# A change to a kernel

A Trainium2 kernel in raw Bass. Each change is traced through the code before it is run; then its result is given, and at the end why.

## The inputs

From the reference program:

~~~python
kernel_name = 'mk_decoder_preln_d2_seqx_r8_73dbb5'
~~~

The reference program's inputs, by name, type and shape:

~~~text
x: float32 [16, 56, 256]
ctx_2048: float32 [16, 1500, 256]
mask_BxSx4224_bf0: bool [16, 56, 528]
L0_attn_W_qkv: float32 [8192, 256]
L0_attn_W_z: float32 [4096, 256]
L0_attn_W_b: float32 [32, 256]
L0_attn_W_a: float32 [32, 256]
L0_attn_conv_w: float32 [8192, 4]
L0_attn_dt_bias: float32 [32]
L0_attn_A_log: float32 [32]
L0_attn_norm_w: float32 [128]
L0_attn_W_out: float32 [256, 4096]
L0_xattn_wq: float32 [256, 256]
L0_xattn_wk: float32 [256, 256]
L0_xattn_wv: float32 [256, 256]
L0_xattn_wo: float32 [256, 256]
L0_ffn_gate_w: float32 [8, 256]
L0_ffn_w1: float32 [8, 512, 256]
L0_ffn_w2: float32 [8, 256, 512]
L0_ffn_w3: float32 [8, 512, 256]
L1_attn_Wq: float32 [256, 256]
L1_attn_bq: float32 [256]
L1_attn_Wk: float32 [128, 256]
L1_attn_bk: float32 [128]
L1_attn_Wv: float32 [128, 256]
L1_attn_bv: float32 [128]
L1_attn_Wo: float32 [256, 256]
L1_attn_bo: float32 [256]
L1_attn_rand_matrix: float32 [8, 16]
L1_xattn_Wq: float32 [256, 2048]
L1_xattn_Wk: float32 [256, 512]
L1_xattn_Wv: float32 [256, 512]
L1_xattn_Wo: float32 [2048, 256]
L1_xattn_q_norm_w: float32 [128]
L1_xattn_k_norm_w: float32 [128]
L1_ffn_W_r: float32 [8, 256]
L1_ffn_b_r: float32 [8]
L1_ffn_W1: float32 [1024, 256]
L1_ffn_b1: float32 [1024]
L1_ffn_W2: float32 [256, 1024]
L1_ffn_b2: float32 [256]
L1_ffn_A1: float32 [8, 8, 256]
L1_ffn_B1: float32 [8, 1024, 8]
L1_ffn_A2: float32 [8, 8, 1024]
L1_ffn_B2: float32 [8, 256, 8]
~~~

## The kernel

This version passes the check below. Parts that the changes do not touch are left out, as marked.

~~~python
from collections import namedtuple
from contextlib import ExitStack
import numpy as np
import concourse.bass as bass
from concourse import mybir
F32 = mybir.dt.float32
F32R = mybir.dt.float32r
ALU = mybir.AluOpType
ACT = mybir.ActivationFunctionType
AX = mybir.AxisListType
BATCH, SEQ, HID = 16, 56, 256
PAIRS = BATCH // 2
PT = 2 * SEQ
TOK = BATCH * SEQ
HALF = TOK // 2
HPAIRS = PAIRS // 2
CC = HID // 128
BANK = 512
SPLIT_TERMS = ((0, 0), (0, 1), (1, 0))
NK, DK, NV, KC = 16, 128, 32, 4
VPK = NV // NK
GROUPS = 4
GK = NK // GROUPS
GV = GK * VPK
SYS = PAIRS * GV
UNITS = PAIRS * GV // 4
BLK = SEQ // 2
CTX, KT = 1500, 125
NKT = CTX // KT
# ... lines 30 to 35 stand in the diff
AF = AD // 2
QKH = AH + AHKV
XH, XKV, XD = 16, 4, 128
XG = XH // XKV
GDN_BATCHES = 3
class Shared:
    pass
def sb(nc, ctx, name, shape, dt=F32):
    return ctx.enter_context(nc.sbuf_tensor(f"{name}_sb", list(shape), dt))
def pb(nc, ctx, name, banks):
    return ctx.enter_context(nc.psum_tensor(name, [128, banks, BANK], F32))
# ... lines 47 to 50 left out
def sems(nc, ctx, tag, names, pairs="", slots=""):
    ctx.callback(nc.all_engine_barrier)
    found = [sem(nc, ctx, f"{tag}_{n}") for n in names.split()]
    found += [[sem(nc, ctx, f"{tag}_{n}{j}") for j in range(2)] for n in pairs.split()]
    found += [[sem(nc, ctx, f"{tag}_{n}{j}") for j in range(ContextValues.SLOTS)] for n in slots.split()]
    return namedtuple("Semaphores", f"{names} {pairs} {slots}")(*found)
def load_constants(nc, k, t):
    with ExitStack() as ctx:
        s = sems(nc, ctx, "init", "loaded filled")
        block = ctx.enter_context(nc.Block())
        @block.sync
        def _(sp):
            sp.dma_start(k.x[:], t["x"].rearrange("(p q) d -> q p d", q=PT)).then_inc(s.loaded, 16)
            sp.dma_start(k.ident[:], t["ident"]).then_inc(s.loaded, 16)
            sp.wait_ge(s.loaded, 32)
        @block.gpsimd
        def _(pool):
            nc.gpsimd.memset(k.ones[:], 1.0).then_inc(s.filled, 1)
            nc.gpsimd.memset(k.minus_half[:], -0.5).then_inc(s.filled, 1)
            nc.gpsimd.memset(k.half[:], 0.5).then_inc(s.filled, 1)
            nc.gpsimd.memset(k.eps6[:], 1e-6).then_inc(s.filled, 1)
            pool.wait_ge(s.filled, 4)
def store_result(nc, k, out):
    with ExitStack() as ctx:
        s = sems(nc, ctx, "end", "stored")
        block = ctx.enter_context(nc.Block())
        @block.sync
# ... lines 78 to 90 stand in the diff
        @block.sync
        def _(sp):
            for dst, src in loads:
                sp.dma_start(dst, src).then_inc(s.loaded, 16)
            for dst, src, landed in early:
                sp.dma_start(dst, src).then_inc(landed, 16)
            sp.wait_ge(s.loaded, 16 * len(loads))
        @block.vector
        def _(dve):
# ... lines 100 to 107 left out
            for p in range(PAIRS):
                nc.vector.tensor_scalar(xn[:, p, :], k.x[:, p, :], meanvar[:, p, 0:1], rstd[:, p:p + 1],
                                        ALU.subtract, ALU.mult).then_inc(s.xn_ready, 1)
            for b in (1, 3):
                dve.wait_ge(s.turned, b + 1)
                nc.vector.tensor_copy(k.xnT[:, b % CC, (b // CC) * HALF:(b // CC + 1) * HALF],
                                      ps[:, b, 0:HALF]).then_inc(s.copied, 1)
        @block.gpsimd
        def _(pool):
            pool.wait_ge(s.var_ready, 1)
            nc.gpsimd.tensor_tensor(rstd[:], vareps[:], k.minus_half[0:PT, 0:PAIRS], ALU.pow)\
                .then_inc(s.rstd_ready, 1)
        @block.tensor
        def _(pe):
            for b in range(4):
                pe.wait_ge(s.xn_ready, HPAIRS * (b // CC + 1))
                for p in range(HPAIRS):
                    last = nc.tensor.transpose(ps[:, b, p * PT:(p + 1) * PT],
                                               xn[:, (b // CC) * HPAIRS + p, (b % CC) * 128:(b % CC + 1) * 128],
                                               k.ident[0:PT, 0:PT])
                last.then_inc(s.turned, 1)
        @block.scalar
        def _(act):
            for b in (0, 2):
                act.wait_ge(s.turned, b + 1)
                nc.scalar.copy(k.xnT[:, b % CC, (b // CC) * HALF:(b // CC + 1) * HALF],
                               ps[:, b, 0:HALF]).then_inc(s.copied, 1)
def overlap_view(tensor, base, count, width):
    first = tensor[:, base, 0:width]
    return bass.AP(tensor=first.tensor, offset=first.offset, ap=[list(first.ap[0]), [1, count], [1, width]])
def gdn_gates(nc, k, t):
    with ExitStack() as ctx:
        wba = sb(nc, ctx, "gg_wba", [128, CC, 2 * NV])
        rows = sb(nc, ctx, "gg_rows", [PT, 2 * NV])
# ... lines 142 to 152 left out
        ps = pb(nc, ctx, "gg_ps", 1)
        s = sems(nc, ctx, "gg", "product expb onep a_ready absa expa lna rate dt_ready done")
        block = ctx.enter_context(nc.Block())
        psv = ps[0:PT, 0, :].rearrange("q (p n) -> q p n", p=PAIRS)
        @block.tensor
        def _(pe):
            for p in range(PAIRS):
                for c in range(CC):
                    last = nc.tensor.matmul(psv[:, p, :], k.xnT[:, c, p * PT:(p + 1) * PT], wba[:, c, :],
                                            start=(c == 0), stop=(c == CC - 1))
            last.then_inc(s.product, 1)
        @block.scalar
        def _(act):
            act.wait_ge(s.product, 1)
            nc.scalar.activation(exp_b[:], psv[:, :, 0:NV], ACT.Exp, scale=-1.0).then_inc(s.expb, 1)
            nc.scalar.activation(rate[:], rows[:, NV:2 * NV], ACT.Exp).then_inc(s.rate, 1)
            act.wait_ge(s.absa, 1)
            nc.scalar.activation(exp_a[:], absa[:], ACT.Exp, scale=-1.0).then_inc(s.expa, 1)
            act.wait_ge(s.expa, 1)
            nc.scalar.activation(ln_a[:], exp_a[:], ACT.Ln, bias=1.0).then_inc(s.lna, 1)
# ... lines 173 to 194 left out
def gdn_project(nc, k, t, grp, s, ctx):
    w = sb(nc, ctx, "gp_w", [128, 2, 4 * CC * 128 + 4 * KC])
    raw = sb(nc, ctx, "gp_raw", [128, 4, BATCH, KC - 1 + SEQ])
# ... lines 198 to 204 left out
    block = ctx.enter_context(nc.Block())
# ... lines 206 to 212 left out
    def _(sp):
        for h in range(GK):
            if h >= 2:
                sp.wait_ge(s.conv_done, 4 * (grp * GK + h - 1))
            sp.dma_start(w[:, h % 2, :], t["gdn_w"][grp * GK + h]).then_inc(s.w_in[h % 2], 16)
# ... lines 218 to 270 left out
    def _(act):
        for h in range(GK):
# ... lines 273 to 275 left out
            for q in range(8):
                tile, half = q // 2, q % 2
# ... lines 278 to 282 left out
                src = proj[:, q % 4, 0:HALF]
# ... lines 284 to 288 left out
    def _(dve):
        def convolve(h, n, tile):
            dve.wait_ge(s.evac, 8 * n + 2 * tile + 2)
            dst = conv[:, h % 2, tile, :].rearrange("c (b t) -> c b t", t=SEQ)
            for tap in range(KC - 1):
                if tap:
                    dve.wait_ge(s.conv_step, STEPS * n + 2 * tile + tap)
                done = s.conv_done if tap == KC - 2 else s.conv_step
# ... lines 297 to 353 left out
        self.nc, self.k, self.t, self.s, self.ps = nc, k, t, s, ps
        self.batch, self.before = batch, tiles_before
        self.w = sb(nc, ctx, f"{tag}_wv", [128, CC, XKV * XD])
        self.raw = sb(nc, ctx, f"{tag}_vraw", [128, self.SLOTS, CC, 256])
# ... lines 358 to 360 left out
    def load(self, act, y):
        if y >= self.SLOTS:
            act.wait_ge(self.s.v_ps, self.before + 2 * (y - self.SLOTS + 1))
        src = self.t["c_ctxT"][self.batch + y // (NKT // 2)]
        lo = y % (NKT // 2) * 2 * KT
        act.dma_start(self.raw[:, y % self.SLOTS], src[:, :, lo:lo + 256]).then_inc(self.s.v_raw[y % self.SLOTS], 16)
# ... lines 367 to 397 left out
    ps = pb(nc, ctx, "gv_ps", 4)
    ps_v = pb(nc, ctx, "gv_psv", 2)
    made = ContextValues(nc, k, t, s, ctx, "gv", ps_v, grp * GDN_BATCHES, grp * (GDN_BATCHES * NKT))
    block = ctx.enter_context(nc.Block())
    flat = lambda x: x.rearrange("m b r c -> m b (r c)")
# ... lines 403 to 424 left out
        for half in range(2):
# ... lines 426 to 430 left out
        for half in range(2):
# ... lines 432 to 435 left out
        for half in range(2):
# ... lines 437 to 452 left out
        ones = k.ones[0:2 * SYS, 0:2 * BLK].rearrange("m (b r) -> m b r", b=2)
# ... lines 454 to 530 left out
def gdn_output(nc, k, t, grp, s, ctx):
# ... lines 532 to 547 left out
    ps = pb(nc, ctx, "go_ps", 8)
    Y, R, W, O, T, OUT = (0, 1), (2, 3), 4, 5, 6, 7
    block = ctx.enter_context(nc.Block())
# ... lines 551 to 557 left out
    def _(sp):
        sp.dma_start(wo[:], t["gdn_wo"][grp]).then_inc(s.wo_in, 16)
# ... lines 560 to 710 left out
        k.after = sb(nc, ctx, "after", [PT, PT])
# ... lines 712 to 740 left out
def context_projections(nc, k, t):
    with ExitStack() as ctx:
# ... lines 743 to 747 left out
        ps = pb(nc, ctx, "cp_ps", 8)
        s = sems(nc, ctx, "cp", "product even odd padded")
        block = ctx.enter_context(nc.Block())
        @block.gpsimd
        def _(pool):
            nc.gpsimd.memset(k.qP[:, :, :, SEQ:], 0.0).then_inc(s.padded, 1)
            pool.wait_ge(s.padded, 1)
        @block.tensor
        def _(pe):
            for n in range(16):
                if n >= 8:
                    pe.wait_ge((s.even, s.odd)[n % 2], (n - 8) // 2 + 1)
                if n < 8:
                    w, f, half = (wq, wk)[n // 4], n // 2 % 2, n % 2
# ... lines 762 to 773 left out
        def evacuate(eng, n, copy, scaled):
            eng.wait_ge(s.product, n + 1)
            done = (s.even, s.odd)[n % 2]
            if n < 4:
                f, half = n // 2, n % 2
# ... lines 779 to 786 left out
        def _(act):
            for n in range(0, 16, 2):
                evacuate(act, n, nc.scalar.copy, nc.scalar.mul)
        @block.vector
        def _(dve):
            for n in range(1, 16, 2):
                evacuate(dve, n, nc.vector.tensor_copy, nc.vector.tensor_scalar_mul)
def context_softmax(nc, k, t):
    KEYS = CTX + SEQ
    SPAN = KEYS // 4
    NT = NKT + 1
    QT = 4
    LATER = PAIRS - 2
    with ExitStack() as ctx:
        prob = sb(nc, ctx, "cs_prob", [128, KEYS])
        pT = sb(nc, ctx, "cs_pT", [KT, NT, 128])
        negmax = sb(nc, ctx, "cs_negmax", [128, 2])
        total = sb(nc, ctx, "cs_total", [128, 2])
        rtotal = sb(nc, ctx, "cs_rtotal", [128, 2])
# ... lines 806 to 813 left out
        block = ctx.enter_context(nc.Block())
# ... lines 815 to 817 left out
        def _(sp):
            for p in range(2, PAIRS):
                loads = list(context_loads(k, t, p))
                sp.wait_ge(s.scored, p - 1)
                for dst, src, landed in loads[0:2]:
                    sp.dma_start(dst, src).then_inc(landed, 16)
                sp.wait_ge(s.pv, p - 1)
                for dst, src, landed in loads[2:4]:
                    sp.dma_start(dst, src).then_inc(landed, 16)
# ... lines 827 to 896 left out
        def copy_probs(eng, copy, p, r, copied):
            tiles = range(r * QT, min(r * QT + QT, NT))
# ... lines 899 to 917 left out
        def _(dve):
            for i in range(PAIRS + 2):
# ... lines 920 to 937 left out
                if old is not None:
                    j = old % 2
                    dve.wait_ge(s.exped, old + 1)
                    nc.vector.reciprocal(rtotal[:, j:j + 1], total[:, j:j + 1]).then_inc(s.rtotal, 1)
                    dve.wait_ge(s.rtotal, old + 1)
                    dve.wait_ge(s.pv, old + 1)
                    nc.vector.tensor_scalar_mul(o[:], ps_o[:, 0, 0:HID], rtotal[:, j:j + 1]).then_inc(s.o_ready, 1)
def add_projection(nc, k, tag, w, srcT, chunks, bias=None):
    with ExitStack() as ctx:
        ps = pb(nc, ctx, f"{tag}_ps", 8)
        s = sems(nc, ctx, tag, "product biased added")
        block = ctx.enter_context(nc.Block())
        @block.tensor
        def _(pe):
            for p in range(PAIRS):
                for c in range(chunks):
                    last = nc.tensor.matmul(ps[0:PT, p, 0:HID], srcT[:, c, p * PT:(p + 1) * PT], w[:, c, :],
                                            start=(c == 0), stop=(c == chunks - 1))
                last.then_inc(s.product, 1)
        @block.vector
        def _(dve):
            if bias is not None:
                nc.vector.tensor_tensor(k.x[:], k.x[:], bias.unsqueeze(1).broadcast_to([PT, PAIRS, HID]),
                                        ALU.add).then_inc(s.biased, 1)
                dve.wait_ge(s.biased, 1)
            for p in range(PAIRS):
                dve.wait_ge(s.product, p + 1)
                nc.vector.tensor_tensor(k.x[:, p, :], k.x[:, p, :], ps[0:PT, p, 0:HID], ALU.add)\
                    .then_inc(s.added, 1)
def context_attention(nc, k, t):
    with ExitStack() as ctx:
        k.qP = sb(nc, ctx, "ca_qP", [128, CC, BATCH, 64])
        k.knT = sb(nc, ctx, "ca_knT", [128, CC, TOK])
        k.vnew = sb(nc, ctx, "ca_vnew", [SEQ, BATCH, HID])
        k.wo = sb(nc, ctx, "ca_wo", [128, CC, HID])
        k.kvT = sb(nc, ctx, "ca_kvT", [128, 2, 2, CC, CTX])
        k.kv = sb(nc, ctx, "ca_kv", [128, 2, 2, NKT, HID])
        k.ca = sems(nc, ctx, "ca", "", pairs="t_in n_in")
# ... lines 976 to 982 stand in the diff
        earlier = sb(nc, ctx, f"{tag}_earlier", [PT, experts * experts])
        brow = sb(nc, ctx, f"{tag}_brow", [PT, experts]) if bias is not None else None
        logit = sb(nc, ctx, f"{tag}_logit", [PT, PAIRS, experts])
        top = sb(nc, ctx, f"{tag}_top", [PT, PAIRS])
        shifted = sb(nc, ctx, f"{tag}_shifted", [PT, PAIRS, experts])
        ex = sb(nc, ctx, f"{tag}_ex", [PT, PAIRS, experts])
        total = sb(nc, ctx, f"{tag}_total", [PT, PAIRS])
        rtotal = sb(nc, ctx, f"{tag}_rtotal", [PT, PAIRS])
        more = sb(nc, ctx, f"{tag}_more", [PT, N, experts])
        same = sb(nc, ctx, f"{tag}_same", [PT, N, experts])
        tie = sb(nc, ctx, f"{tag}_tie", [PT, N, experts])
        before = sb(nc, ctx, f"{tag}_before", [PT, N, experts])
# ... lines 995 to 1001 stand in the diff
        over_j = lambda x: x[:].unsqueeze(3).broadcast_to([PT, PAIRS, experts, experts])
        over_e = lambda x: x[:].unsqueeze(2).broadcast_to([PT, PAIRS, experts, experts])
        cube = lambda x: x[:].rearrange("q (p e) j -> q p e j", p=PAIRS)
        @block.sync
        def _(sp):
            for dst, src, loaded in loads:
                sp.dma_start(dst, src).then_inc(loaded, 16)
            if awaited is not None:
                sp.wait_ge(*awaited)
# ... lines 1011 to 1013 left out
        def _(pe):
            for p in range(PAIRS):
                for c in range(CC):
                    last = nc.tensor.matmul(ps[0:PT, 0, p * experts:(p + 1) * experts],
                                            k.xnT[:, c, p * PT:(p + 1) * PT], w[:, c, :],
                                            start=(c == 0), stop=(c == CC - 1))
            last.then_inc(s.product, 1)
        @block.scalar
        def _(act):
            if act_work is not None:
                act_work(act)
            act.wait_ge(s.chain, 3)
            nc.scalar.activation(ex[:], shifted[:], ACT.Exp).then_inc(s.ex, 1)
        @block.vector
        def _(dve):
            count = [0]
            def wait_all():
                dve.wait_ge(s.chain, count[0])
            def step(ins):
                ins.then_inc(s.chain, 1)
                count[0] += 1
            dve.wait_ge(s.product, 1)
            raw = ps[0:PT, 0, 0:N].rearrange("q (p e) -> q p e", p=PAIRS)
# ... lines 1037 to 1051 left out
            step(nc.vector.tensor_tensor(k.prob[:], ex[:], rtotal[:].unsqueeze(2)
                                         .broadcast_to([PT, PAIRS, experts]), ALU.mult))
            wait_all()
            step(nc.vector.tensor_tensor(cube(more), over_e(k.prob), over_j(k.prob), ALU.is_gt))
            step(nc.vector.tensor_tensor(cube(same), over_e(k.prob), over_j(k.prob), ALU.is_equal))
            wait_all()
            step(nc.vector.tensor_tensor(cube(tie), cube(same), earlier[:]
                                         .rearrange("q (e j) -> q e j", e=experts).unsqueeze(1)
                                         .broadcast_to([PT, PAIRS, experts, experts]), ALU.mult))
            wait_all()
# ... lines 1062 to 1226 stand in the diff
    PI = float(np.float32(np.pi))
    TWO_PI_HI = 6.28125
    TWO_PI_LO = 2 * np.pi - TWO_PI_HI
    with ExitStack() as ctx:
        w = sb(nc, ctx, "fp_w", [128, CC, 512])
        brow = sb(nc, ctx, "fp_brow", [PT, 512])
# ... lines 1233 to 1250 left out
        ps = pb(nc, ctx, "fp_ps", 8)
        made = ContextValues(nc, k, t, k.fv, ctx, "fp", ps[:, 2:4], GROUPS * GDN_BATCHES, 0)
        s = sems(nc, ctx, "fp", "loaded product biased chain ssqm norm rnorm turned copied feat argued ready sined")
        block = ctx.enter_context(nc.Block())
        by_pair = lambda x, p: x[:, p * QKH:(p + 1) * QKH, :].rearrange("q h d -> q (h d)")
        @block.sync
        def _(sp):
            for dst, name in ((k.wo, "f_wo"), (k.bo, "f_bo")):
                sp.dma_start(dst[:], t[name]).then_inc(s.loaded, 16)
            made.load_weights(sp)
            sp.wait_ge(s.loaded, 32)
# ... lines 1262 to 1309 left out
        def _(dve):
            count = [0]
            def step(ins):
                ins.then_inc(s.chain, 1)
                count[0] += 1
                dve.wait_ge(s.chain, count[0])
# ... lines 1316 to 1351 left out
def feature_mix(nc, k, t):
    QN, KN = AH * AD, AHKV * AD
    with ExitStack() as ctx:
# ... lines 1355 to 1359 left out
        ps = pb(nc, ctx, "fm_ps", 4)
        ps_v = pb(nc, ctx, "fm_psv", 2)
        FIRST = GROUPS * GDN_BATCHES + 1
# ... lines 1363 to 1365 left out
        block = ctx.enter_context(nc.Block())
# ... lines 1367 to 1389 left out
        def _(sp):
# ... lines 1391 to 1397 left out
            flat = k.scratch_f.rearrange("b h t d -> (b h t d)").rearrange("(p q n) -> q p n", q=PT, n=HID)
# ... lines 1399 to 1422 left out
def feature_attention(nc, k, t):
    with ExitStack() as ctx:
# ... lines 1425 to 1429 left out
        k.scratch_f = nc.dram_tensor("scratch_f", [BATCH, AH, SEQ, AD], F32, kind="Internal").ap()
# ... lines 1431 to 1441 left out
def grouped_queries(nc, k, t, pre):
    QUADS = PAIRS * XKV
    with ExitStack() as ctx:
        w = sb(nc, ctx, "gq_w", [128, CC, XH * XD])
        nw = sb(nc, ctx, "gq_nw", [128, 2])
        wraw = sb(nc, ctx, "gq_wraw", [128, CC, XKV * XD])
# ... lines 1448 to 1455 left out
        ps = pb(nc, ctx, "gq_ps", 4)
        pt = pb(nc, ctx, "gq_pt", 2)
        s = sems(nc, ctx, "gq", "product squared ssq mean rms normed turned weight copied")
        out = [sem(nc, ctx, f"gq_out{j}") for j in range(2)]
        block = ctx.enter_context(nc.Block())
# ... lines 1461 to 1546 left out
def grouped_softmax(nc, k, t, pre):
    HP = XH // 2
    TILES = [2, 2, 2, 2, 2, 2, 0, 0]
    FIRST = [sum(TILES[:h]) for h in range(HP + 1)]
    QT = 4
# ... lines 1552 to 1554 left out
    with ExitStack() as ctx:
# ... lines 1556 to 1568 left out
        prob = sb(nc, ctx, "gx_prob", [PT, 2, CTX])
        pT = sb(nc, ctx, "gx_pT", [KT, NKT, 2, PT])
        negmax = sb(nc, ctx, "gx_negmax", [PT, 2])
        total = sb(nc, ctx, "gx_total", [PT, 2])
        rtotal = sb(nc, ctx, "gx_rtotal", [PT, 2])
# ... lines 1574 to 1579 left out
        turned = [sem(nc, ctx, f"gx_turned{j}") for j in range(2)]
        copied = [sem(nc, ctx, f"gx_copied{j}") for j in range(2)]
        block = ctx.enter_context(nc.Block())
        quad = lambda x: x.rearrange("q (v n) -> q v n", v=4)
        TURNS = 2 * NKT + 2 * HP * ROUNDS
# ... lines 1585 to 1587 left out
            def turn(kind, e, x):
                nonlocal n
                tasks.append((kind, e, x, n % 2, n // 2))
                n += 1
# ... lines 1592 to 1611 left out
                        tasks.append(("split", e, tile // QT, None, None))
# ... lines 1613 to 1664 left out
            def load(n):
                sp.wait_ge(pre.split, 2 * n)
                sp.dma_start(k.raw[:], t["x_ctxT"][n]).then_inc(pre.raw_in, 16)
# ... lines 1668 to 1913 left out
        k.raw = sb(nc, ctx, "ga_raw", [128, CC, KS])
# ... lines 1915 to 1918 left out
def lora_slots(nc, k, a1):
    ER = E1 * R1
    with ExitStack() as ctx:
        chosen = sb(nc, ctx, "ls_chosen", [PT, 2, PAIRS, E1])
        z = sb(nc, ctx, "ls_z", [PT, 2, PAIRS, 128])
        ps = pb(nc, ctx, "ls_ps", 1)
        pt = pb(nc, ctx, "ls_pt", 4)
        s = sems(nc, ctx, "ls", "product onehot chosen weight scaled zeroed masked turned copied low summed")
        block = ctx.enter_context(nc.Block())
        psv = ps[0:PT, 0, :].rearrange("q (p n) -> q p n", p=PAIRS)
        @block.gpsimd
        def _(pool):
            nc.gpsimd.memset(z[:], 0.0).then_inc(s.zeroed, 1)
# ... lines 1932 to 1946 left out
        def _(act):
            for n in range(4):
                act.wait_ge(s.turned, n + 1)
                nc.scalar.copy(k.zs[:, 0, n // 2, (n % 2) * HALF:(n % 2 + 1) * HALF], pt[:, n, 0:HALF])\
                    .then_inc(s.copied, 1)
        @block.vector
        def _(dve):
# ... lines 1954 to 1973 left out
            for n in range(4):
                dve.wait_ge(s.copied, n + 1)
                cols = slice((n % 2) * HALF, (n % 2 + 1) * HALF)
                nc.vector.tensor_tensor(k.zs[:, 1, n // 2, cols], pt[:, n, 0:HALF], k.zs[:, 0, n // 2, cols],
                                        ALU.subtract).then_inc(s.low, 1)
def lora_mlp(nc, k, w1s, b1xs, b1, w2a2, b2x, b2):
    FT = F1 // 128
    ER = E1 * R1
    with ExitStack() as ctx:
# ... lines 1983 to 1986 left out
        up = pb(nc, ctx, "lm_up", 4)
        down = pb(nc, ctx, "lm_down", 2)
        pt = pb(nc, ctx, "lm_pt", 2)
        s = sems(nc, ctx, "lm", "upped differed based changed first_gelued gelued downed weighed parted zeroed summed turned copied last added")
        block = ctx.enter_context(nc.Block())
        N = 2 * FT
# ... lines 1993 to 1995 left out
        def _(pool):
            nc.gpsimd.memset(z2[:], 0.0).then_inc(s.zeroed, 1)
        @block.tensor
        def _(pe):
            for n in range(N):
                f, half = n // 2, n % 2
                cols = slice(half * HALF, (half + 1) * HALF)
                if n >= 2:
                    pe.wait_ge(s.based, n - 1)
                terms = [(w1s[:, a, c, f * 128:(f + 1) * 128], k.xs[:, b, c, cols])
# ... lines 2006 to 2040 left out
        def _(act):
            for n in range(N + 1):
                if n < N:
                    f, half = n // 2, n % 2
# ... lines 2045 to 2047 left out
                if n:
                    f, half = (n - 1) // 2, (n - 1) % 2
# ... lines 2050 to 2093 left out
def routed_lora(nc, k, t):
    with ExitStack() as ctx:
        k.t = t
        k.prob = sb(nc, ctx, "rl_prob", [PT, PAIRS, E1])
        k.rank = sb(nc, ctx, "rl_rank", [PT, PAIRS, E1])
        k.onehot = sb(nc, ctx, "rl_onehot", [PT, 2, PAIRS, E1])
        k.onehotw = sb(nc, ctx, "rl_onehotw", [PT, 2, PAIRS, E1])
        k.wchoice = sb(nc, ctx, "rl_wchoice", [PT, 2, PAIRS])
        k.wsum = sb(nc, ctx, "rl_wsum", [PT, PAIRS])
        k.zs = sb(nc, ctx, "rl_zs", [128, 2, 2, TOK], F32R)
        k.xs = sb(nc, ctx, "rl_xs", [128, 2, CC, TOK], F32R)
        ER, FT = E1 * R1, F1 // 128
        a1 = sb(nc, ctx, "rl_a1", [128, CC, ER])
        w1 = sb(nc, ctx, "rl_w1", [128, CC, F1])
# ... lines 2108 to 2115 left out
        operands = ((a1, "l_a1"), (w1, "l_w1"), (b1x, "l_b1x"), (b1, "l_b1"), (w2a2, "l_w2a2"), (b2x, "l_b2x"),
                    (b2, "l_b2"))
        to_split = ((k.xs, k.xnT), (w1s, w1), (b1xs, b1x))
        def high_parts(act):
            for parts, src in to_split:
                if src is w1:
                    act.wait_ge(s.loaded, 16 * len(operands))
                nc.scalar.copy(parts[:, 0], src[:]).then_inc(s.high, 1)
        def low_parts(pool):
            for n, (parts, src) in enumerate(to_split):
                pool.wait_ge(s.high, n + 1)
                nc.gpsimd.tensor_tensor(parts[:, 1], src[:], parts[:, 0], ALU.subtract).then_inc(s.low, 1)
            pool.wait_ge(s.low, len(to_split))
        route(nc, k, "r1", "ln5", t["r1_w"], t["r1_b"], loads=[(dst[:], t[name], s.loaded) for dst, name in operands],
              awaited=(s.loaded, 16 * len(operands)), pool_work=low_parts,
              act_work=high_parts)
# ... lines 2132 to 2137 left out
        k.xnT = sb(nc, ctx, "xnT", [128, CC, TOK])
        k.ident = sb(nc, ctx, "ident", [128, 128])
        k.ones = sb(nc, ctx, "ones", [128, 128])
        k.minus_half = sb(nc, ctx, "minus_half", [128, 48])
        k.eps6 = sb(nc, ctx, "eps6", [128, 32])
        k.half = sb(nc, ctx, "half", [128, 8])
# ... lines 2144 to 2150 left out
def lay_out(**inputs):
    a = {n: np.asarray(v) for n, v in inputs.items()}
    f = np.ascontiguousarray
    def chunked(w):
        return f(w.T.reshape(-1, 128, w.shape[0]).transpose(1, 0, 2))
    def rows(v, n):
# ... lines 2157 to 2162 left out
    for h in range(NK):
        r0 = [qd + h * DK, h * DK, 2 * qd + 2 * h * DK, 2 * qd + (2 * h + 1) * DK]
# ... lines 2165 to 2179 left out
    ctxT = np.zeros((BATCH, 128, CC, CTX + 6), np.float32)
    ctxT[..., 0:CTX] = a["ctx_2048"].reshape(BATCH, CTX, CC, 128).transpose(0, 3, 2, 1)
    o["c_ctxT"] = ctxT
    nat = np.zeros((BATCH, 128, NKT, HID), np.float32)
    nat[:, 0:KT] = a["ctx_2048"].reshape(BATCH, NKT, KT, HID).transpose(0, 2, 1, 3)
    o["c_ctx"] = nat
    for n in "qkvo":
        o[f"c_w{n}"] = chunked(a[f"L0_xattn_w{n}"])
    o["r0_w"] = chunked(a["L0_ffn_gate_w"])
# ... lines 2189 to 2195 stand in the diff
    o["f_wo"] = chunked(a["L1_attn_Wo"])
    o["f_bo"] = rows(a["L1_attn_bo"], PT)
    inv = (1.0 / np.float32(10000.0) ** (np.arange(0, AD, 2, dtype=np.float32) / AD)).astype(np.float32)
    ang = np.arange(SEQ, dtype=np.float32)[:, None] * inv[None, :]
    ang = np.concatenate([ang, ang], axis=1)
    sign = np.where(np.arange(AD) < AF, -1.0, 1.0).astype(np.float32)
    o["f_cos"] = f(np.tile(np.cos(ang), (2, 1)))
    o["f_sin"] = f(np.tile(np.sin(ang) * sign, (2, 1)))
# ... lines 2204 to 2235 left out
~~~

## The check

Each version is built for the chip and then run in the instruction-level simulator with its race detector on. The run must end, and the outputs must be finite and agree with the reference within bounds. A version can fail by a data race, a semaphore race, a deadlock, NaN or inf, wrong values, a read of memory that it has not written, or a refusal by the build. The simulator fills memory that was never written with NaN and refuses most reads of bytes that still belong to an earlier tile.

## Change 1, to the kernel above

~~~diff
--- before.py
+++ after.py
@@ -30,6 +30,8 @@
 KS = 500
 NKS = CTX // KS
 E0, F0 = 8, 512
+ECUTS = TOK // 128
+ETILES, WSLOTS = 2 * ECUTS + E0 - 1, 4
 E1, R1, F1 = 8, 8, 1024
 LSCALE = 2.0
 AH, AHKV, AD = 16, 8, 16
@@ -78,13 +80,13 @@
         def _(sp):
             sp.dma_start(out.rearrange("(p q) d -> q p d", q=PT), k.x[:]).then_inc(s.stored, 16)
             sp.wait_ge(s.stored, 16)
-def layernorm(nc, k, tag, loads, early=()):
+def layernorm(nc, k, tag, loads, early=(), keep=None):
     with ExitStack() as ctx:
         stats = sb(nc, ctx, f"{tag}_stats", [PT, PAIRS, 6])
         meanvar = sb(nc, ctx, f"{tag}_meanvar", [PT, PAIRS, 2])
         vareps = sb(nc, ctx, f"{tag}_vareps", [PT, PAIRS])
         rstd = sb(nc, ctx, f"{tag}_rstd", [PT, PAIRS])
-        xn = sb(nc, ctx, f"{tag}_xn", [PT, PAIRS, HID])
+        xn = keep if keep is not None else sb(nc, ctx, f"{tag}_xn", [PT, PAIRS, HID])
         ps = pb(nc, ctx, f"{tag}_ps", 4)
         s = sems(nc, ctx, tag, "loaded stats meanvar var_ready rstd_ready xn_ready turned copied")
         block = ctx.enter_context(nc.Block())
@@ -976,7 +978,7 @@
         context_projections(nc, k, t)
         context_softmax(nc, k, t)
 def route(nc, k, tag, norm_tag, weight, bias, experts=8, loads=(), awaited=None,
-          pool_work=None, act_work=None):
+          pool_work=None, act_work=None, keep=None):
     N = PAIRS * experts
     with ExitStack() as ctx:
         w = sb(nc, ctx, f"{tag}_w", [128, CC, experts])
@@ -995,7 +997,7 @@
         operands = [(w[:], weight), (earlier[:], k.t["earlier"])]
         if bias is not None:
             operands.append((brow[:], bias))
-        layernorm(nc, k, norm_tag, operands)
+        layernorm(nc, k, norm_tag, operands, keep=keep)
         ps = pb(nc, ctx, f"{tag}_ps", 1)
         s = sems(nc, ctx, tag, "product ex chain")
         block = ctx.enter_context(nc.Block())
@@ -1062,165 +1064,254 @@
             step(nc.vector.tensor_tensor(before[:], more[:], tie[:], ALU.add))
             wait_all()
             step(nc.vector.tensor_reduce(k.rank[:].rearrange("q p e -> q (p e)"), before[:], AX.X, ALU.add))
-def expert_weights(nc, k):
+def expert_slots(nc, k, t, s, plan):
+    CUTS, AT = plan[:, 128:128 + ECUTS], plan[:, 128 + ECUTS:128 + ECUTS + ETILES]
+    EARLIER = plan[:, 128 + ECUTS + ETILES:128 + ECUTS + ETILES + E0 * E0]
+    PART = plan[:, 128 + ECUTS + ETILES + E0 * E0:]
     with ExitStack() as ctx:
-        picked = sb(nc, ctx, "ew_picked", [PT, PAIRS, E0])
-        total = sb(nc, ctx, "ew_total", [PT, PAIRS])
-        rtotal = sb(nc, ctx, "ew_rtotal", [PT, PAIRS])
-        s = sems(nc, ctx, "ew", "picked total rtotal done")
+        picked = sb(nc, ctx, "es_picked", [PT, PAIRS + 1, E0])
+        onehot = sb(nc, ctx, "es_onehot", [PT, 2, PAIRS, E0])
+        over = sb(nc, ctx, "es_over", [128, E0, ECUTS])
+        tiles = sb(nc, ctx, "es_tiles", [128, E0])
+        before = sb(nc, ctx, "es_before", [128, E0, E0])
+        first = sb(nc, ctx, "es_first", [128, E0])
+        end = sb(nc, ctx, "es_end", [128, E0])
+        place = sb(nc, ctx, "es_place", [PT, PAIRS, E0])
+        chosen = sb(nc, ctx, "es_chosen", [PT, 2, PAIRS, E0])
+        slotf = sb(nc, ctx, "es_slotf", [PT, 2, PAIRS])
+        passed = sb(nc, ctx, "es_passed", [128, ETILES, E0])
+        expert = sb(nc, ctx, "es_expert", [128, ETILES])
+        rowf = sb(nc, ctx, "es_rowf", [128, ETILES])
+        weighed = sb(nc, ctx, "es_weighed", [PT, 2, PAIRS, E0])
+        wraw = sb(nc, ctx, "es_wraw", [PT, 2, PAIRS])
+        total = sb(nc, ctx, "es_total", [PT, PAIRS])
+        rtotal = sb(nc, ctx, "es_rtotal", [PT, PAIRS])
+        ps = pb(nc, ctx, "es_ps", 1)
+        count = ps[:, 0, 0:(PAIRS + 1) * E0].rearrange("q (p e) -> q p e", e=E0)
+        w_in = (s.w_in0, s.w_in1, s.w_in2, s.w_in3)
         block = ctx.enter_context(nc.Block())
+        @block.sync
+        def _(sp):
+            sp.wait_ge(s.cleared, 16)
+        @block.tensor
+        def _(pe):
+            pe.wait_ge(s.picked, 3)
+            nc.tensor.matmul(count, plan[0:PT, 0:128], picked[:], start=True, stop=False)
+            for p in range(PAIRS):
+                last = nc.tensor.matmul(count[:, p + 1:, :], k.ones[0:PT, :],
+                                        picked[:, p, :].unsqueeze(1).broadcast_to([PT, PAIRS - p, E0]),
+                                        start=False, stop=(p == PAIRS - 1))
+            last.then_inc(s.counted, 1)
         @block.vector
         def _(dve):
-            nc.vector.scalar_tensor_tensor(out=picked[:], in0=k.rank[:], scalar=1.5, in1=k.prob[:],
-                                           op0=ALU.is_lt, op1=ALU.mult).then_inc(s.picked, 1)
-            dve.wait_ge(s.picked, 1)
-            nc.vector.tensor_reduce(total[:], picked[:], AX.X, ALU.add).then_inc(s.total, 1)
-            dve.wait_ge(s.total, 1)
-            nc.vector.reciprocal(rtotal[:], total[:]).then_inc(s.rtotal, 1)
-            dve.wait_ge(s.rtotal, 1)
-            nc.vector.tensor_tensor(k.wfull[:], picked[:], rtotal[:].unsqueeze(2)
-                                    .broadcast_to([PT, PAIRS, E0]), ALU.mult).then_inc(s.done, 1)
-def swiglu_split(nc, k, s, pool, e, j, step):
-    SPLITS = 4
-    cols = (slice(0, 2 * CC * F0), slice(2 * CC * F0, None))[step // 2]
-    if step == 0:
-        pool.wait_ge(s.raw_in, 16 * e + 16)
-    high, low = k.ws[:, j, 0, cols], k.ws[:, j, 1, cols]
-    if step % 2 == 0:
-        nc.gpsimd.tensor_tensor(high, k.raw[:, cols], k.ones[:, 0:1].broadcast_to([128, high.shape[1]]),
-                                ALU.mult).then_inc(s.split, 1)
-    else:
-        pool.wait_ge(s.split, SPLITS * e + step)
-        nc.gpsimd.tensor_tensor(low, k.raw[:, cols], high, ALU.subtract).then_inc(s.split, 1)
-def swiglu_experts(nc, k, t, s):
+            done = [0]
+            def step(ins):
+                ins.then_inc(s.planned, 1)
+                done[0] += 1
+            def settled():
+                dve.wait_ge(s.planned, done[0])
+            nc.vector.memset(picked[:, PAIRS, :], 0.0).then_inc(s.picked, 1)
+            nc.vector.tensor_scalar(picked[:, 0:PAIRS, :], k.rank[:], 1.5, None, ALU.is_lt).then_inc(s.picked, 2)
+            for m in range(2):
+                step(nc.vector.tensor_scalar(onehot[:, m], k.rank[:], float(m), None, ALU.is_equal))
+            settled()
+            step(nc.vector.tensor_tensor(weighed[:], onehot[:], k.prob[:].unsqueeze(1)
+                                         .broadcast_to([PT, 2, PAIRS, E0]), ALU.mult))
+            settled()
+            step(nc.vector.tensor_reduce(wraw[:], weighed[:], AX.X, ALU.add))
+            dve.wait_ge(s.counted, 1)
+            step(nc.vector.tensor_tensor(over[:], count[:, PAIRS, :].unsqueeze(2).broadcast_to([128, E0, ECUTS]),
+                                         CUTS.unsqueeze(1).broadcast_to([128, E0, ECUTS]), ALU.is_gt))
+            settled()
+            step(nc.vector.tensor_reduce(tiles[:], over[:], AX.X, ALU.add))
+            settled()
+            step(nc.vector.tensor_tensor(before[:], tiles[:].unsqueeze(1).broadcast_to([128, E0, E0]),
+                                         EARLIER.rearrange("q (e j) -> q e j", j=E0), ALU.mult))
+            settled()
+            step(nc.vector.tensor_reduce(first[:], before[:], AX.X, ALU.add))
+            settled()
+            step(nc.vector.scalar_tensor_tensor(out=place[:], in0=first[0:PT, :].unsqueeze(1)
+                                                .broadcast_to([PT, PAIRS, E0]), scalar=128.0,
+                                                in1=count[0:PT, 0:PAIRS, :], op0=ALU.mult, op1=ALU.add))
+            settled()
+            step(nc.vector.tensor_tensor(chosen[:], onehot[:], place[:].unsqueeze(1)
+                                         .broadcast_to([PT, 2, PAIRS, E0]), ALU.mult))
+            settled()
+            step(nc.vector.tensor_reduce(slotf[:], chosen[:], AX.X, ALU.add))
+            settled()
+            nc.vector.tensor_copy(k.slots[:], slotf[:]).then_inc(s.slots, 1)
+            step(nc.vector.tensor_tensor(end[:], first[:], tiles[:], ALU.add))
+            settled()
+            step(nc.vector.tensor_tensor(passed[:], end[:].unsqueeze(1).broadcast_to([128, ETILES, E0]),
+                                         AT.unsqueeze(2).broadcast_to([128, ETILES, E0]), ALU.is_lt))
+            settled()
+            step(nc.vector.tensor_reduce(expert[:], passed[:], AX.X, ALU.add))
+            settled()
+            step(nc.vector.tensor_scalar(rowf[:], expert[:], float(E0 - 1), 128.0, ALU.min, ALU.mult))
+            settled()
+            nc.vector.tensor_scalar(k.rows[:], rowf[:], PART, None, ALU.add).then_inc(s.rows, 1)
+            step(nc.vector.tensor_tensor(total[:], wraw[:, 0, :], wraw[:, 1, :], ALU.add))
+            settled()
+            step(nc.vector.reciprocal(rtotal[:], total[:]))
+            settled()
+            step(nc.vector.tensor_tensor(k.wchoice[:], wraw[:], rtotal[:].unsqueeze(1)
+                                         .broadcast_to([PT, 2, PAIRS]), ALU.mult))
+            settled()
+        @block.gpsimd
+        def _(pool):
+            pool.wait_ge(s.cleared, 16)
+            pool.wait_ge(s.slots, 1)
+            for m in range(2):
+                for p in range(PAIRS):
+                    nc.gpsimd.indirect_dma_start(k.slot_rows, bass.IndirectOffsetOnAxis(k.slots[:, m, p:p + 1], 0),
+                                                 k.xn[:, p, :], None).then_inc(s.scattered, 16)
+            pool.wait_ge(s.rows, 1)
+            for i in range(WSLOTS):
+                nc.gpsimd.indirect_dma_start(k.we[:, i, :], None, t["s_w"],
+                                             bass.IndirectOffsetOnAxis(k.rows[:, i:i + 1], 0)).then_inc(w_in[i], 16)
+            pool.wait_ge(s.scattered, 32 * PAIRS)
+def expert_tiles(nc, k, t, s):
     FT = F0 // 128
     W13 = CC * F0
     with ExitStack() as ctx:
-        gate = sb(nc, ctx, "sw_gate", [128, 2, HALF])
-        hid = sb(nc, ctx, "sw_hid", [128, 2, HALF])
-        hs = sb(nc, ctx, "sw_hs", [128, 2, 2, FT, TOK], F32R)
-        up = pb(nc, ctx, "sw_up", 4)
-        down = pb(nc, ctx, "sw_down", 4)
+        xr = sb(nc, ctx, "et_xr", [128, 3, HID])
+        xT = sb(nc, ctx, "et_xT", [128, 2, CC, 128])
+        gate = sb(nc, ctx, "et_gate", [128, 2, FT * 128])
+        hid = sb(nc, ctx, "et_hid", [128, 2, FT, 128])
+        res = sb(nc, ctx, "et_res", [128, 2, HID])
+        got = sb(nc, ctx, "et_got", [PT, PAIRS, 2, HID])
+        up = pb(nc, ctx, "et_up", 4)
+        pt = pb(nc, ctx, "et_pt", 2)
+        down = pb(nc, ctx, "et_down", 2)
+        w_in, x_in = (s.w_in0, s.w_in1, s.w_in2, s.w_in3), (s.x_in0, s.x_in1, s.x_in2)
+        got_in = (s.got0, s.got1, s.got2, s.got3, s.got4, s.got5, s.got6, s.got7)
         block = ctx.enter_context(nc.Block())
-        w13 = [[[k.ws[:, j, a, m * W13:(m + 1) * W13].rearrange("c (k n) -> c k n", k=CC) for m in range(2)]
-                for a in range(2)] for j in range(2)]
-        w2 = [[k.ws[:, j, a, 2 * W13:].rearrange("c (k n) -> c k n", k=FT) for a in range(2)] for j in range(2)]
-        Q = 2 * FT
-        SPLITS = 4
-        def tile(x, q):
-            return x[:, q % FT, (q // FT) * HALF:(q // FT + 1) * HALF]
+        w13 = [[k.we[:, j, m * W13:(m + 1) * W13].rearrange("c (k n) -> c k n", k=CC) for m in range(2)]
+               for j in range(WSLOTS)]
+        w2 = [k.we[:, j, 2 * W13:].rearrange("c (k n) -> c k n", k=FT) for j in range(WSLOTS)]
+        flat = lambda x: x.rearrange("q f n -> q (f n)")
         @block.sync
         def _(sp):
-            for e in range(1, E0):
-                sp.wait_ge(s.split, SPLITS * e)
-                sp.dma_start(k.raw[:], t["s_w"][e]).then_inc(s.raw_in, 16)
+            def load(i):
+                if i >= 3:
+                    sp.wait_ge(s.turned, i - 2)
+                sp.dma_start(xr[:, i % 3, :], k.slot_rows[i * 128:(i + 1) * 128]).then_inc(x_in[i % 3], 16)
+            for i in range(3):
+                load(i)
+            for i in range(ETILES):
+                if i + 3 < ETILES:
+                    load(i + 3)
+                sp.wait_ge(s.evicted, i + 1)
+                sp.dma_start(k.result_rows[i * 128:(i + 1) * 128], res[:, i % 2, :]).then_inc(s.res_out[i % 2], 16)
         @block.tensor
         def _(pe):
-            with pe.Fori(0, E0 // 2) as i:
-                for j in range(2):
-                    e = i * 2 + j
-                    pe.wait_ge(s.split, SPLITS * e + 2)
-                    for q in range(Q):
-                        f, half = q % FT, q // FT
-                        pe.wait_ge(s.hidden, Q * e + max(q - 1, 0))
-                        for m in range(2):
-                            terms = [(c, a, b) for c in range(CC) for a, b in SPLIT_TERMS]
-                            for c, a, b in terms:
-                                last = nc.tensor.matmul(up[:, (q % 2) * 2 + m, 0:HALF],
-                                                        w13[j][a][m][:, c, f * 128:(f + 1) * 128],
-                                                        k.xs[:, b, c, half * HALF:(half + 1) * HALF],
-                                                        start=((c, a, b) == terms[0]), stop=((c, a, b) == terms[-1]))
+            for n in range(ETILES + 2):
+                i = n
+                if i < ETILES:
+                    pe.wait_ge(x_in[i % 3], 16 * (i // 3) + 16)
+                    if i >= 2:
+                        pe.wait_ge(s.xT, i - 1)
+                    for c in range(CC):
+                        last = nc.tensor.transpose(pt[:, i % 2, c * 128:(c + 1) * 128],
+                                                   xr[:, i % 3, c * 128:(c + 1) * 128], k.ident[:])
+                    last.then_inc(s.turned, 1)
+                i = n - 1
+                if 0 <= i < ETILES:
+                    pe.wait_ge(s.xT, i + 1)
+                    pe.wait_ge(w_in[i % WSLOTS], 16 * (i // WSLOTS) + 16)
+                    if i >= 2:
+                        pe.wait_ge(s.hidden, i - 1)
+                    for m in range(2):
+                        for f in range(FT):
+                            for c in range(CC):
+                                last = nc.tensor.matmul(up[:, i % 2 * 2 + m, f * 128:(f + 1) * 128],
+                                                        w13[i % WSLOTS][m][:, c, f * 128:(f + 1) * 128],
+                                                        xT[:, i % 2, c, :], start=(c == 0), stop=(c == CC - 1))
                         last.then_inc(s.upped, 1)
-                    pe.wait_ge(s.split, SPLITS * e + 4)
-                    for p in range(PAIRS):
-                        if p % HPAIRS == 0:
-                            pe.wait_ge(s.high, Q * e + (p // HPAIRS + 1) * FT)
-                            pe.wait_ge(s.low, Q * e + (p // HPAIRS + 1) * FT)
-                        pe.wait_ge(s.added, PAIRS * e + max(p - 3, 0))
-                        terms = [(f, a, b) for f in range(FT) for a, b in SPLIT_TERMS]
-                        for f, a, b in terms:
-                            last = nc.tensor.matmul(down[0:PT, p % 4, 0:HID], hs[:, j, a, f, p * PT:(p + 1) * PT],
-                                                    w2[j][b][:, f, :], start=((f, a, b) == terms[0]),
-                                                    stop=((f, a, b) == terms[-1]))
-                        last.then_inc(s.used[j], 1)
+                i = n - 2
+                if 0 <= i < ETILES:
+                    pe.wait_ge(s.hidden, i + 1)
+                    if i >= 2:
+                        pe.wait_ge(s.evicted, i - 1)
+                    for f in range(FT):
+                        last = nc.tensor.matmul(down[:, i % 2, 0:HID], hid[:, i % 2, f, :], w2[i % WSLOTS][:, f, :],
+                                                start=(f == 0), stop=(f == FT - 1))
+                    last.then_inc(s.downed, 1)
         @block.scalar
         def _(act):
-            with act.Fori(0, E0 // 2) as i:
-                for j in range(2):
-                    e = i * 2 + j
-                    for q in range(Q + 1):
-                        if q < Q:
-                            act.wait_ge(s.upped, Q * e + q + 1)
-                            act.wait_ge(s.hidden, Q * e + max(q - 1, 0))
-                            nc.scalar.activation(gate[:, q % 2, :], up[:, (q % 2) * 2, 0:HALF], ACT.Silu)\
-                                .then_inc(s.gated, 1)
-                        if q == 1:
-                            act.wait_ge(s.used[j], PAIRS * i)
-                        if q:
-                            act.wait_ge(s.hidden, Q * e + q)
-                            nc.scalar.copy(tile(hs[:, j, 0], q - 1), hid[:, (q - 1) % 2, :]).then_inc(s.high, 1)
+            for n in range(ETILES + 1):
+                i = n
+                if i < ETILES:
+                    act.wait_ge(s.upped, 2 * i + 1)
+                    if i >= 2:
+                        act.wait_ge(s.hidden, i - 1)
+                    nc.scalar.activation(gate[:, i % 2, :], up[:, i % 2 * 2, :], ACT.Silu).then_inc(s.gated, 1)
+                i = n - 1
+                if 0 <= i < ETILES:
+                    act.wait_ge(s.downed, i + 1)
+                    if i >= 2:
+                        act.wait_ge(s.res_out[i % 2], 16 * (i // 2))
+                    nc.scalar.copy(res[:, i % 2, :], down[:, i % 2, 0:HID]).then_inc(s.evicted, 1)
         @block.vector
         def _(dve):
-            with dve.Fori(0, E0 // 2) as i:
-                for j in range(2):
-                    e = i * 2 + j
-                    for q in range(Q + 1):
-                        if q < Q:
-                            dve.wait_ge(s.gated, Q * e + q + 1)
-                            dve.wait_ge(s.high, Q * e + max(q - 1, 0))
-                            dve.wait_ge(s.low, Q * e + max(q - 1, 0))
-                            nc.vector.tensor_tensor(hid[:, q % 2, :], gate[:, q % 2, :],
-                                                    up[:, (q % 2) * 2 + 1, 0:HALF], ALU.mult).then_inc(s.hidden, 1)
-                        if q:
-                            dve.wait_ge(s.high, Q * e + q)
-                            nc.vector.tensor_tensor(tile(hs[:, j, 1], q - 1), hid[:, (q - 1) % 2, :],
-                                                    tile(hs[:, j, 0], q - 1), ALU.subtract).then_inc(s.low, 1)
-                    for p in range(PAIRS):
-                        dve.wait_ge(s.used[j], PAIRS * i + p + 1)
-                        nc.vector.scalar_tensor_tensor(out=k.x[:, p, :], in0=down[0:PT, p % 4, 0:HID],
-                                                       scalar=k.wfull[:, p, bass.ds(e, 1)], in1=k.x[:, p, :],
-                                                       op0=ALU.mult, op1=ALU.add).then_inc(s.added, 1)
+            for n in range(ETILES + 1):
+                i = n
+                if i < ETILES:
+                    dve.wait_ge(s.turned, i + 1)
+                    if i >= 2:
+                        dve.wait_ge(s.upped, 2 * (i - 1))
+                    nc.vector.tensor_copy(flat(xT[:, i % 2]), pt[:, i % 2, 0:HID]).then_inc(s.xT, 1)
+                i = n - 1
+                if 0 <= i < ETILES:
+                    dve.wait_ge(s.gated, i + 1)
+                    dve.wait_ge(s.upped, 2 * i + 2)
+                    if i >= 2:
+                        dve.wait_ge(s.downed, i - 1)
+                    nc.vector.tensor_tensor(flat(hid[:, i % 2]), gate[:, i % 2, :], up[:, i % 2 * 2 + 1, :],
+                                            ALU.mult).then_inc(s.hidden, 1)
+            for p in range(PAIRS):
+                for m in range(2):
+                    dve.wait_ge(got_in[p], 32)
+                    if m:
+                        dve.wait_ge(s.added, 2 * p + 1)
+                    nc.vector.scalar_tensor_tensor(out=k.x[:, p, :], in0=got[:, p, m, :],
+                                                   scalar=k.wchoice[:, m, p:p + 1], in1=k.x[:, p, :],
+                                                   op0=ALU.mult, op1=ALU.add).then_inc(s.added, 1)
         @block.gpsimd
         def _(pool):
-            def turn(i, last):
-                for j in range(2):
-                    e = i * 2 + j
-                    if not (last and j == 1):
-                        pool.wait_ge(s.used[1 - j], PAIRS * (i + j))
-                        for step in range(4):
-                            swiglu_split(nc, k, s, pool, e + 1, 1 - j, step)
-            with pool.Fori(0, E0 // 2 - 1) as i:
-                turn(i, False)
-            turn(E0 // 2 - 1, True)
+            for i in range(WSLOTS, ETILES):
+                pool.wait_ge(s.downed, i - WSLOTS + 1)
+                nc.gpsimd.indirect_dma_start(k.we[:, i % WSLOTS, :], None, t["s_w"],
+                                             bass.IndirectOffsetOnAxis(k.rows[:, i:i + 1], 0))\
+                    .then_inc(w_in[i % WSLOTS], 16)
+            for j in range(2):
+                pool.wait_ge(s.res_out[j], 16 * ((ETILES + 1 - j) // 2))
+            for p in range(PAIRS):
+                for m in range(2):
+                    nc.gpsimd.indirect_dma_start(got[:, p, m, :], None, k.result_rows,
+                                                 bass.IndirectOffsetOnAxis(k.slots[:, m, p:p + 1], 0))\
+                        .then_inc(got_in[p], 16)
 def routed_swiglu(nc, k, t):
     with ExitStack() as ctx:
         k.t = t
         k.prob = sb(nc, ctx, "rs_prob", [PT, PAIRS, E0])
         k.rank = sb(nc, ctx, "rs_rank", [PT, PAIRS, E0])
-        k.wfull = sb(nc, ctx, "rs_wfull", [PT, PAIRS, E0])
-        W = 2 * CC * F0 + F0 // 128 * HID
-        k.raw = sb(nc, ctx, "rs_raw", [128, W])
-        k.ws = sb(nc, ctx, "rs_ws", [128, 2, 2, W], F32R)
-        k.xs = sb(nc, ctx, "rs_xs", [128, 2, CC, TOK], F32R)
-        s = sems(nc, ctx, "sw", "raw_in split first_high x_split upped gated hidden high low added", pairs="used")
-        W13 = 2 * CC * F0
-        first = ((k.xs[:, 0], k.xs[:, 1], k.xnT[:]), (k.ws[:, 0, 0, 0:W13], k.ws[:, 0, 1, 0:W13], k.raw[:, 0:W13]),
-                 (k.ws[:, 0, 0, W13:], k.ws[:, 0, 1, W13:], k.raw[:, W13:]))
-        def high_parts(act):
-            for high, low, src in first:
-                if src is first[1][2]:
-                    act.wait_ge(s.raw_in, 16)
-                nc.scalar.copy(high, src).then_inc(s.first_high, 1)
-        def low_parts(pool):
-            for n, (high, low, src) in enumerate(first):
-                pool.wait_ge(s.first_high, n + 1)
-                done, by = (s.x_split, 1) if n == 0 else (s.split, 2)
-                nc.gpsimd.tensor_tensor(low, src, high, ALU.subtract).then_inc(done, by)
-            pool.wait_ge(s.x_split, 1)
-        route(nc, k, "r0", "ln2", t["r0_w"], None, loads=[(k.raw[:], t["s_w"][0], s.raw_in)],
-              pool_work=low_parts, act_work=high_parts)
-        expert_weights(nc, k)
-        swiglu_experts(nc, k, t, s)
+        k.wchoice = sb(nc, ctx, "rs_wchoice", [PT, 2, PAIRS])
+        k.slots = sb(nc, ctx, "rs_slots", [PT, 2, PAIRS], mybir.dt.uint32)
+        k.rows = sb(nc, ctx, "rs_rows", [128, ETILES], mybir.dt.uint32)
+        plan = sb(nc, ctx, "rs_plan", [128, t["s_plan"].shape[1]])
+        k.xn = sb(nc, ctx, "rs_xn", [PT, PAIRS, HID])
+        k.we = sb(nc, ctx, "rs_we", [128, WSLOTS, 2 * CC * F0 + F0 // 128 * HID])
+        k.slot_rows = nc.dram_tensor("slot_rows", [ETILES * 128, HID], F32, kind="Internal").ap()
+        k.result_rows = nc.dram_tensor("result_rows", [ETILES * 128, HID], F32, kind="Internal").ap()
+        s = sems(nc, ctx, "rs", "cleared plan_in picked counted planned slots rows scattered turned xT upped gated hidden "
+                 "downed evicted added w_in0 w_in1 w_in2 w_in3 x_in0 x_in1 x_in2 "
+                 "got0 got1 got2 got3 got4 got5 got6 got7", pairs="res_out")
+        route(nc, k, "r0", "ln2", t["r0_w"], None, keep=k.xn,
+              loads=[(plan[:], t["s_plan"], s.plan_in), (k.slot_rows, t["s_empty"], s.cleared)],
+              awaited=(s.plan_in, 16))
+        expert_slots(nc, k, t, s, plan)
+        expert_tiles(nc, k, t, s)
 def feature_products(nc, k, t):
     NH = PAIRS * QKH
     MAGIC = 1.5 * 2.0 ** 23
@@ -2189,7 +2280,13 @@
     e = np.arange(E0)
     o["earlier"] = rows((e[None, :] < e[:, None]).astype(np.float32).reshape(-1), PT)
     w1, w2, w3 = a["L0_ffn_w1"], a["L0_ffn_w2"], a["L0_ffn_w3"]
-    o["s_w"] = f(np.stack([np.concatenate([chunked(w1[i]).reshape(128, -1), chunked(w3[i]).reshape(128, -1),
+    row = np.concatenate([128.0 * np.arange(ECUTS), np.arange(ETILES) + 0.5, (e[None, :] < e[:, None]).reshape(-1)])
+    after = np.zeros((128, 128))
+    after[0:PT, 0:PT] = np.arange(PT)[:, None] < np.arange(PT)[None, :]
+    o["s_plan"] = f(np.concatenate([after, np.broadcast_to(row, (128, row.size)), np.arange(128)[:, None]],
+                                   axis=1).astype(np.float32))
+    o["s_empty"] = np.zeros((ETILES * 128, HID), np.float32)
+    o["s_w"] = f(np.concatenate([np.concatenate([chunked(w1[i]).reshape(128, -1), chunked(w3[i]).reshape(128, -1),
                                            chunked(w2[i]).reshape(128, -1)], axis=1) for i in range(E0)]))
     o["f_w"] = chunked(np.concatenate([a["L1_attn_Wq"], a["L1_attn_Wk"], a["L1_attn_Wv"]]))
     o["f_b"] = rows(np.concatenate([a["L1_attn_bq"], a["L1_attn_bk"], a["L1_attn_bv"]]), PT)
~~~

### Trace

1. Hunks in order.
   - Constants: `ECUTS` = 896/128 = 7, `ETILES` = 2·7+8−1 = 21, `WSLOTS` = 4.
   - `layernorm` and `route`: a `keep` buffer can stand in for `xn`.
   - `expert_weights`, `swiglu_split` and `swiglu_experts` go. `expert_slots` (PSUM `es_ps`, 1 bank) and `expert_tiles` (`et_up` 4, `et_pt` 2, `et_down` 2 banks) replace them.
   - `routed_swiglu`: `k.slots` and `k.rows` (uint32), `plan`, `k.xn`, `k.we`, DRAM `slot_rows` and `result_rows`, a new semaphore set.
   - `lay_out`: `s_plan`, `s_empty`, and `s_w` now concatenated along rows.

2. `keep`: `k.xn` is [PT, PAIRS, HID], as the private `xn` was, and `layernorm` writes all eight pairs. The scatter reads it after `route` has ended. `sems` registers `all_engine_barrier` as an exit callback, so a barrier lies between. `route` is now called without `pool_work`; the lines that place it are left out. The default `None` stands in the printed signature.

3. The plan's columns: `after` 128, cuts 7, AT 21, EARLIER 64, PART 1, in all 221. The slices start at 128, 135, 156 and 220, so PART is [128,1]. All 128 partitions are loaded, and `awaited=(s.plan_in, 16)` makes SP wait within `route`. `s.cleared` is not awaited there, but SP and Pool wait for 16 in `expert_slots` before any scatter.

4. Counting. The memset of `picked[:, 8]` adds 1 and the `is_lt` adds 2; PE waits for 3, which only both can give. The first matmul starts on 72 columns with lhsT [112,128] and moving [112,9,8]. Then p=0 adds to blocks 1..8 (8 blocks), p=3 to 4..8 (5), p=7 to block 8 (1); the broadcast sizes 8−p match. Does a `start=False` matmul add? The first set the bits for all 72 columns, and the Trainium skill's PSUM page says a matmul without the first flag accumulates where the bit is set. Block p ends as earlier picks in the same pair (`after[q',q]` = q'<q) plus all earlier pairs; block 8 holds totals on all 128 partitions, since `ones[0:PT,:]` has 128 columns. Columns 0–63 never receive `stop`, but on the chip that flag has no effect on the data, and `s.counted` comes from the last matmul.

5. Slots. `over` compares totals with 0,128,…,768, so `tiles` = ceil(n/128), at most 7. `before[e,j]` = tiles[j]·(j<e), so `first` is an exclusive sum. `place` = 128·first + count; `chosen` and its reduction pick one expert. Two tokens of one expert have different counts and experts have disjoint tiles, so indices are unique within a DMA and across DMAs. Worst case: 1792 picks give at most 14+7 = 21 tiles, hence rows 0..2687, within `ETILES * 128`. All are exact integers in fp32.

6. Experts of tiles. `end[e] < i+0.5` counts experts finished by tile i; unused tiles give 8, clipped to 7. Rows are 128·e + partition, at most 1023, which fits `s_w` of 8·128 rows of 3072 values. `k.we` has 2·2·512 + 4·256 = 3072 columns as well.

7. DVE ordering. Each dependent step has `settled()` before it: `weighed` after `onehot`, `slotf` after `chosen`, `k.slots` after `slotf`, `k.rows` after `rowf`. `wraw` is read by `total` much later, past several `settled()` calls. A two-PSUM-input instruction? `over` and `place` each take one PSUM input and one SBUF input, all starting at partition 0.

8. Pool in `expert_slots`: waits `cleared` 16, `slots` 1, then sixteen scatters, each +16, total 256 = `32 * PAIRS`, awaited in full. Could unordered scatters into `slot_rows` be a write race? Step 5 gives distinct rows, so no bytes are shared. Whether a detector judges real addresses or whole tensors is not printed; this remains a risk. The four weight gathers wait for `rows` and write `k.we` from `k.rows`, both owned by the outer context, so freeing the `es_` buffers does not touch them.

9. Loading x tiles. SP loads 0,1,2 into slots 0,1,2; load 3 waits `turned` ≥ 1, load 20 waits ≥ 18 (tile 17 turned, same slot 2). PE waits `x_in[i%3]` at 16·(i//3)+16: 16 for i=0, 32 for 3, 112 for 20. The next DMA on a semaphore is issued only after PE passed the previous wait. Two in flight on one semaphore therefore do not arise.

10. PE buffers. Tile 2's transpose into pt bank 0 waits `xT` ≥ 1. Tile 2's up matmuls into banks 0 and 1 wait `hidden` ≥ 1; DVE's `hidden` itself waited for `gated`, so ScalarE's read of bank 0 is covered too. Bank groups over f run start/stop to completion before the next start clears the bits. Tile 2's down waits `evicted` ≥ 1. `upped` rises twice per tile: ScalarE waits 2i+1 and reads bank 0, while PE writes bank 1; DVE waits 2i+2. No bank is shared.

11. SBUF rings. `xT` of tile 2 waits `upped` ≥ 2 (tile 0 finished). `gate` waits `hidden` ≥ i−1, `hid` waits `downed` ≥ i−1. `res` for tile 2 waits `res_out[0]` ≥ 16, for tile 20 ≥ 160: ten earlier even stores. Weight reload 4 waits `downed` ≥ 1, reload 20 waits ≥ 17, tile 16 in the same slot; PE waits 16·(20//4)+16 = 96. All close on a consumer's completion increment.

12. Deadlock? PE trip n does turn n, up n−1, down n−2. Down n−2 needs `hidden` n−1, made in DVE trip n−1 after `gated` n−1, made in ScalarE trip n−2 from up n−2 at PE trip n−1. DVE trip n needs `turned` n+1 for its copy first, from PE trip n's first part. Its inputs precede each time. SP trip n−3 loads x of tile n, behind `evicted` n−3, whose down was PE trip n−2. Last trips: n=21 does up 20 and down 19, n=22 does down 20; SP's last wait is `evicted` 21. No cycle.

13. Return path. Pool waits `res_out[0]` ≥ 16·11 and `res_out[1]` ≥ 16·10; stores are 11 even and 10 odd. Every gather of `result_rows` follows all stores. Unused rows were zeroed, so nothing unwritten is read. Each `got_in[p]` receives two DMAs and is awaited at 32. The second add to `k.x[:, p]` waits `added` ≥ 2p+1. Only DVE writes `k.x` here.

14. Values. Up: `w13[c,f]`ᵀ·xT gives [f, token]; down: `hid`ᵀ·w2 gives [token, HID]. The m=0 bank is w1 with Silu, m=1 is w3, matching the concatenation w1, w3, w2. `wchoice` = prob/(sum of the two), as the removed code formed. Operands are plain fp32.

15. Resources. Banks are 4+2+2 = 8 after `es_ps` is released. SBUF: `we` is 48 KiB per partition and `got` 16 KiB, replacing `ws` of 48 KiB, `raw` of 12 KiB, `xs` of 14 KiB and `hs` of 56 KiB, so use falls. Indirect DMAs go through GpSimd, as the Trainium skill's DMA page requires.

16. Weighing. No fault was found on the printed lines. The riskiest new access is the sixteen unordered scatters into `slot_rows`; distinct indices from `place` keep them apart, and `pool.wait_ge(s.scattered, 32 * PAIRS)` closes the later reads. The remaining doubt is conservative treatment of dynamic addresses. The forecast is a pass.

Verdict before the run: it passes the check (chance of passing: 77 in 100).

### Result

The version passed the check. It also gave the right result on a Trainium2 chip.

## Why change 1 passed

A near version failed with a semaphore race:

~~~text
SemaphoreRace: DVE (I-7029) waits for semaphore $125 rs_got0 >= 32, which can be met by Pool (I-7142) (incremented it to 16), Pool (I-7145) (incremented it to 32) and also by Pool (I-7178) (incremented it to 112), Pool (I-7181) (incremented it to 128): on hardware the wait may pass after either.
~~~

From that version to this one:

~~~diff
--- before.py
+++ after.py
@@ -1185,4 +1185,5 @@
         down = pb(nc, ctx, "et_down", 2)
         w_in, x_in = (s.w_in0, s.w_in1, s.w_in2, s.w_in3), (s.x_in0, s.x_in1, s.x_in2)
+        got_in = (s.got0, s.got1, s.got2, s.got3, s.got4, s.got5, s.got6, s.got7)
         block = ctx.enter_context(nc.Block())
         w13 = [[k.we[:, j, m * W13:(m + 1) * W13].rearrange("c (k n) -> c k n", k=CC) for m in range(2)]
@@ -1271,5 +1272,5 @@
             for p in range(PAIRS):
                 for m in range(2):
-                    dve.wait_ge(s.got[p % 2], 32 * (p // 2) + 32)
+                    dve.wait_ge(got_in[p], 32)
                     if m:
                         dve.wait_ge(s.added, 2 * p + 1)
@@ -1290,5 +1291,5 @@
                     nc.gpsimd.indirect_dma_start(got[:, p, m, :], None, k.result_rows,
                                                  bass.IndirectOffsetOnAxis(k.slots[:, m, p:p + 1], 0))\
-                        .then_inc(s.got[p % 2], 16)
+                        .then_inc(got_in[p], 16)
 def routed_swiglu(nc, k, t):
     with ExitStack() as ctx:
@@ -1305,5 +1306,6 @@
         k.result_rows = nc.dram_tensor("result_rows", [ETILES * 128, HID], F32, kind="Internal").ap()
         s = sems(nc, ctx, "rs", "cleared plan_in picked counted planned slots rows scattered turned xT upped gated hidden "
-                 "downed evicted added w_in0 w_in1 w_in2 w_in3 x_in0 x_in1 x_in2", pairs="res_out got")
+                 "downed evicted added w_in0 w_in1 w_in2 w_in3 x_in0 x_in1 x_in2 "
+                 "got0 got1 got2 got3 got4 got5 got6 got7", pairs="res_out")
         route(nc, k, "r0", "ln2", t["r0_w"], None, keep=k.xn,
               loads=[(plan[:], t["s_plan"], s.plan_in), (k.slot_rows, t["s_empty"], s.cleared)],
~~~

The easiest place to break is the return path. Pool issues sixteen gathers of `k.result_rows` into `got` with no wait between them, while DVE takes the pairs one at a time.

`got_in[p]`, awaited by `dve.wait_ge(got_in[p], 32)`, keeps this right. Pair p's semaphore receives exactly its own two gathers, 16 + 16, so 32 can only mean that both gathers have landed.

The near version used `s.got[p % 2]` and waited for `32 * (p // 2) + 32`. Four pairs shared each semaphore: eight gathers, 128 in all. Its message shows `rs_got0 >= 32` open to I-7142 and I-7145 (to 16 and 32) and also to I-7178 and I-7181 (to 112 and 128). By those counts they are likely pair 0's and pair 6's gathers.

The deciding rule comes from the Trainium skill's DMA page, and the message enforces it. A DMA's engines finish independently, and two DMAs in flight on one semaphore can fill each other's count, so a partial total does not say whose data landed. On a chip DVE could then read `got` for pair 0 early; for the near version that is not run.

The rings `x_in`, `w_in` and `res_out` do reuse semaphores. There each next DMA is issued only after the previous count was awaited, as with `sp.wait_ge(s.turned, i - 2)`.

The trace in hindsight. The forecast was right. Step 13 decided it: "Each `got_in[p]` receives two DMAs and is awaited at 32". Step 9 gave the companion reason for `x_in`, one DMA in flight per semaphore.



Recounted: 221 plan columns, at most 21 tiles, scatters totalling 256, stores 11 and 10.

On step 8's doubt, the detector reported no race among the sixteen scatters, which no wait separates; the result does not show whether it judges real addresses or whole tensors. The result also settles, for this kernel, step 4's reliance on `start=False` matmuls accumulating over the 72 started columns, on the simulator and on the chip. Step 2 rested on left-out lines for where `pool_work` is placed.

To carry over. When several DMAs are issued without waits between them and a consumer takes them in parts, check that each wait asks for the full total of everything in flight on its semaphore; otherwise give each part its own semaphore.
